# A change to a kernel

A Trainium2 kernel in raw Bass. Each change is traced through the code before it is run; then its result is given, and at the end why.

## The inputs

The reference program's inputs, by name, type and shape:

~~~text
x: float32 [8, 512, 256]
ctx_1024: float32 [8, 512, 256]
mask_Bx16xSxS2_ff0: float32 [8, 16, 512, 512]
L0_attn_Wq_amp: float32 [256, 256]
L0_attn_Wk_amp: float32 [256, 256]
L0_attn_Wq_phi: float32 [256, 256]
L0_attn_Wk_phi: float32 [256, 256]
L0_attn_Wv: float32 [256, 256]
L0_attn_Wo: float32 [256, 256]
L0_attn_score_log_scale: float32 [16]
L0_xattn_W_q: float32 [256, 512]
L0_xattn_W_k: float32 [256, 512]
L0_xattn_W_v: float32 [256, 256]
L0_xattn_W_o: float32 [256, 256]
L0_xattn_lambda_q1: float32 [16, 16]
L0_xattn_lambda_k1: float32 [16, 16]
L0_xattn_lambda_q2: float32 [16, 16]
L0_xattn_lambda_k2: float32 [16, 16]
L0_xattn_rms_scale: float32 [16]
L0_ffn_w_router: float32 [256]
L0_ffn_w_block: float32 [256, 256]
~~~

## The kernel

This version passes the check below. Parts that the changes do not touch are left out, as marked.

~~~python
import numpy as np
from contextlib import ExitStack
import concourse.bass as bass
from concourse import mybir
P = 128
B, S, D, H = 8, 512, 256, 16
DH = D // H
TB = S // P
DC = D // P
F = 2 * DH
TERMS = P // F
VW = DH + 1
HALF = H // 2
BANK = 512
# ... lines 15 to 22 left out
QUADS1, QUADS2 = H // 4, H // 2
GROUPS1, GROUPS2 = 5, 8
G1, G2 = QUADS1 * GROUPS1, QUADS2 * GROUPS2
G = G1 + G2
SLOTS = 7
assert G % SLOTS == 0
SETS = QUADS1 + 2 * QUADS2
def self_place(r, kb):
    p, odd = divmod(r, 2)
    bank, off = [[(0, 0), (1, 0), (2, 0), (1, 384)], [(3, 0), (4, 0), (2, 256), (4, 384)]][odd][kb]
    return 5 * p + bank, off, S - kb * P
# ... lines 34 to 60 stand in the diff
    + [(("attT2", c), ("attT2_sb", c), "X") for c in range(DC)]
    + [(("o1T", 2), ("att1", 2), "S")]
    + [(("wo2", p), ("y2", p), "X") for p in range(2)]
    + [(("o1T", 3), ("att1", 3), "S"), (("k2", 0, 0), ("k2_split", 0), "S")]
# ... lines 65 to 80 stand in the diff
    xT_in=1, x_in=1, ctx_in=1, mask_in0=H, mask_in1=H, out_st=1,
    misc_full=0, scores=G, exps=G, causal=QUADS1 * 10, pv=SETS, oT_sb=QUADS1 + QUADS2, mask_seen=2 * H,
    abs_x=TB, exp_x=TB, ln_x=TB, softplus=TB, v1_sb=TB, sq1=TB, ss1=TB, rs_ln=1, rs=1, rs_scaled=1, amp_n=TB,
    tanh=TB, sin=TB, abs_t=TB, cos=TB, w_cos=TB, w_sin=TB, hi1=4 * TB, lo1=4 * TB, dup1=6 * TB,
    q1_stacked=2 * TB, k1_stacked=2 * TB, den1=QUADS1, rden1=QUADS1, att1=QUADS1,
    attT1_sb=DC, y1=2, stats1=TB, aggr1=TB, ln1_var=1, ln1_rstd=1, x1=TB, x1T_sb=DC,
    k2_hi=2 * TB, k2_split=2 * TB, k2_dup=4 * TB, v2_sb=TB, q2_hi=2 * TB, q2_split=2 * TB, q2_dup=2 * TB,
    q2_stacked=2 * TB, k2_stacked=4 * TB, o2_sb=QUADS2, rden2=1, rden2_lam=1, o2_norm=1, o2_diff=1, o2_sq=1, o2_ms=1,
    rms_ln=1, rms_r=1, att2=1, attT2_sb=DC, y2=2, stats2=TB, aggr2=TB, ln2_var=1, ln2_rstd=1, x2=TB, x2T_sb=DC,
    route=TB, srow_sb=2, gt=2 * TB - 1, eq=TB, cnt_sum=1, rank=1, sel=1, keep=1, half_sel=1,
    h_sb=2, h_sq=1, h_w=1, h_u=1, h_tanh=1, h_g=1, h_gs=TB, y3=TB, stats3=TB, aggr3=TB, ln3_var=1, ln3_rstd=1, out=TB,
# ... lines 92 to 113 left out
    k2_split=TB, q2_split=TB, q2_stacked=TB, k2_stacked=2 * TB, o2_sb=0, rden2=0, rden2_lam=0, o2_norm=0, o2_diff=0,
# ... lines 115 to 124 left out
        number, self.bank, self.claims = {}, {}, {}
        last = {} if wraps is None else {n % 2: (*u[1], u[2], wraps) for n, u in enumerate(uses[-2:])}
        for n, (use, event, side) in enumerate(uses):
# ... lines 128 to 139 left out
        self.it, self.reg, self.off = it, reg, off
    def at(self, n, const=0):
        return self.off * n + const if self.reg is None else self.reg * n + (self.off * n + const)
# ... lines 143 to 146 left out
        self.b0 = Batch(self, reg, B - 1 if order is LAST else 0)
        self.b1 = self.b0 if exact else Batch(self, reg, 0 if order is FIRST else 1)
        self.per = PER_EXACT if exact else PER
def build(nc, t):
    f32, f16, i32 = mybir.dt.float32, mybir.dt.float16, mybir.dt.int32
    ALU, ACT, AX = mybir.AluOpType, mybir.ActivationFunctionType, mybir.AxisListType
    with ExitStack() as ctx:
# ... lines 154 to 157 left out
        sem = {e: ctx.enter_context(nc.semaphore(e)) for e in (*PER, *ROUND, "s_k", "s_q", "c_k", "c_q", "above", "flag_sum", "flag_pe", "flag")}
# ... lines 159 to 164 left out
        w_v2, w_o2, w_ffn = sb("w_v2", [DC, D]), sb("w_o2", [DC, D]), sb("w_ffn", [DC, D])
# ... lines 166 to 173 left out
        xT, x_tok, ctxT = sb("xT", [DC, S]), sb("x_tok", [TB, D]), sb("ctxT", [DC, S])
# ... lines 175 to 182 left out
        vals1, vals2 = sb("vals1", [TB, H, VW]), sb("vals2", [TB, H, VW])
        ex = sb("ex", [SLOTS, 2 * BANK])
# ... lines 185 to 187 left out
        den1, rden1 = sb("den1", [QUADS1, TB, 4]), sb("rden1", [TB, 4])
        att1, att2, att_T = sb("att1", [TB, D]), sb("att2", [TB, D]), sb("att_T", [DC, S])
        x1, x2 = sb("x1", [TB, D]), sb("x2", [TB, D])
        xT2 = sb("xT2", [DC, S])
# ... lines 192 to 196 left out
        ok_t = small[:, S:S + 2 * TB * H]
# ... lines 198 to 204 left out
        flat = lambda a: a.rearrange("p a b -> p (a b)")
        psS = [ps("psS0", 2 * BANK), ps("psS1", 2 * BANK)]
        psO = [ps("psO0", BANK), ps("psO1", BANK)]
        psM = [ps("psM0", BANK), ps("psM1", BANK)]
        def nth(b, event, k=0):
# ... lines 210 to 218 left out
        def bank(b, use):
            return psM[b.it.order.bank[use]]
        def bank16(b, use):
            return bank(b, use)[:, :].bitcast(f16)
        def filled(b, use):
            o = b.it.order
            n = o.base + o.number[use] + 1
            return sem["misc_full"], n if b.it.reg is None else b.it.reg * o.len + n
# ... lines 227 to 231 left out
        def nth_in_round(i, event, k=0):
# ... lines 233 to 244 left out
        nothing = lambda *a: None
# ... lines 246 to 251 left out
        JK = NC4 * S
# ... lines 253 to 265 left out
        def _(sp_):
# ... lines 267 to 292 left out
            def load_ctx(b):
                n = b.at(1)
                sp_.wait_ge(*nth(b, "k2_split", -1))
                sp_.wait_ge(*nth(b, "v2_sb", -1))
                sp_.dma_start(ctxT[:], t["ctxT"][n].rearrange("(c p) s -> p c s", p=P)).then_inc(sem["ctx_in"], 16)
# ... lines 298 to 301 left out
            def load_mask(b, batch, n):
                rows = t["mask"][batch, n // 2].rearrange("(p a) k -> p (a k)", p=P)
# ... lines 304 to 320 stand in the diff
                def mask_round(i, c, qb, r):
                    sp_.wait_ge(*nth_in_round(i, "c_z", -1))
# ... lines 323 to 429 left out
        def _(act):
# ... lines 431 to 453 left out
                                         ).then_inc(sem["exps"], 1)
# ... lines 455 to 467 left out
                nc.scalar.activation(tt[:, a, :], bank(b, ("amp", a))[:, :], ACT.Abs).then_inc(sem["abs_x"], 1)
# ... lines 469 to 472 left out
            def phases(b):
# ... lines 474 to 477 left out
                    nc.scalar.activation(tt[:, a, :], bank(b, ("phi", a))[:, :], ACT.Tanh).then_inc(sem["tanh"], 1)
# ... lines 479 to 488 left out
            def amplitude_rs(b):
                rsqrt(b, flat(rs[:]), flat(ss[:]), 1.0 / DH, SELF_EPS, ("ss1", TB - 1), "rs_ln", "rs")
            def rms(b):
                rsqrt(b, flat(ms2), flat(ms2), 1.0 / DH, RMS_EPS, ("o2_ms", 0), "rms_ln", "rms_r")
            def gelu(b):
                act.wait_ge(*nth(b, "h_sb", 1))
                nc.scalar.activation(g_t, h_t, ACT.Square).then_inc(sem["h_sq"], 1)
                table("sin_tanh")
# ... lines 497 to 524 stand in the diff
                    log_part(b, a)
# ... lines 526 to 531 stand in the diff
            run(act, body)
            if_needed(act, again)
        @block.vector
        def _(dve):
# ... lines 536 to 556 left out
            def scan_mask(b, n):
                dve.wait_ge(*nth(b, f"mask_in{n % 2}", n // 2))
                if n == 0:
                    dve.wait_ge(*nth(b, "bad_max", -1))
                v.tensor_scalar(mask_t[:, n % 2, :], mask_t[:, n % 2, :], 0.0, 0.0, ALU.not_equal, ALU.max,
                                accum_out=mask_bad[:, n:n + 1]).then_inc(sem["mask_seen"], 1)
            def layer_norm_stats(b, a, src, ready, n):
                dve.wait_ge(*nth(b, *ready))
                v.bn_stats(st6[:, n - 1, a, :], src).then_inc(sem[f"stats{n}"], 1)
                dve.wait_ge(*nth(b, f"stats{n}", a))
                hold(dve)
                v.bn_aggr(mv[:, n - 1, a, :], st6[:, n - 1, a, :]).then_inc(sem[f"aggr{n}"], 1)
            def normalise(b, a, dst, src, n, event):
                dve.wait_ge(*nth(b, f"ln{n}_rstd"))
                v.tensor_scalar(dst, src, mv[:, n - 1, a, 0:1], rstd[:, n - 1, a:a + 1], ALU.subtract, ALU.mult
                                ).then_inc(sem[event], 1)
            def heads(half):
                return slice(half * HALF, (half + 1) * HALF)
            def stack(b, use, event, k, dst, scale=None):
                dve.wait_ge(*filled(b, use))
                src = bank16(b, use).rearrange("p (h c) -> p h c", h=HALF)
                if scale is None:
                    v.tensor_copy(dst, src).then_inc(sem[event], 1)
                else:
                    v.tensor_scalar(dst, src, scale, None, ALU.mult).then_inc(sem[event], 1)
            def softplus(b, a):
                dve.wait_ge(*filled(b, ("amp", a)))
                dve.wait_ge(*nth(b, "ln_x", a))
                if a == 0:
# ... lines 586 to 596 stand in the diff
                                ).then_inc(sem["ss1"], 1)
            def scale_rs(b):
                dve.wait_ge(*nth(b, "rs"))
                v.tensor_tensor(rs[:, :, 0:H], rs[:, :, 0:H], head_scale[:].unsqueeze(1).broadcast_to((P, TB, H)),
                                ALU.mult).then_inc(sem["rs_scaled"], 1)
            def split_self(b, half, a):
# ... lines 603 to 605 left out
                def parts(qk):
                    c = qk * D + half * (HALF * DH)
                    src = work[:, 1:3, a, c:c + HALF * DH].rearrange("p w (h d) -> p w h d", d=DH)
                    dst = s[:, qk * HALF:(qk + 1) * HALF].rearrange("p h t (w d) -> p t w h d", w=2)
# ... lines 610 to 618 left out
                v.tensor_copy(s[:, 0:HALF, 1:3, :], s[:, 0:HALF, 0:4:3, :]).then_inc(sem["dup1"], 1)
                dve.wait_ge(*nth(b, "lo1", 2 * n + 1))
                v.tensor_copy(s[:, HALF:, 1, :], s[:, HALF:, 3, :]).then_inc(sem["dup1"], 1)
                v.tensor_copy(s[:, HALF:, 2, :], s[:, HALF:, 0, :]).then_inc(sem["dup1"], 1)
            def stack_self(b, half, a):
                cs = slice(a * P, (a + 1) * P)
                stack(b, ("qT1", half, a), "q1_stacked", half * TB + a, q_st[:, heads(half), cs])
                stack(b, ("kT1", half, a), "k1_stacked", half * TB + a, k_st[:, 0, heads(half), cs])
# ... lines 627 to 632 left out
                v.tensor_tensor(s[:, HALF:, 3, :], src, s[:, HALF:, 0, :], ALU.subtract).then_inc(sem["k2_split"], 1)
# ... lines 634 to 636 left out
            def stack_k2(b, half, a):
                for j in range(2):
                    stack(b, ("kT2", half, a), "k2_stacked", 2 * (half * TB + a) + j,
                          k_st[:, j, heads(half), a * P:(a + 1) * P], half_mask[:, j:j + 1])
# ... lines 641 to 646 left out
                v.tensor_tensor(s[:, 0:HALF, 3, :], src, s[:, 0:HALF, 0, :], ALU.subtract).then_inc(sem["q2_split"], 1)
                dve.wait_ge(*nth(b, "q2_split", n))
                v.tensor_copy(s[:, 0:HALF, 1:3, :], s[:, 0:HALF, 0:4:3, :]).then_inc(sem["q2_dup"], 1)
            def stack_q2(b, half, a):
                stack(b, ("qT2", half, a), "q2_stacked", half * TB + a, q_st[:, heads(half), a * P:(a + 1) * P])
            def evacuate_oT(b, quad):
                dve.wait_ge(*nth(b, "pv", quad if quad < QUADS1 else QUADS1 + 2 * (quad - QUADS1) + 1))
                v.tensor_copy(oT[:, quad % 2, :], psO[quad % 2][:, :]).then_inc(sem["oT_sb"], 1)
# ... lines 655 to 659 left out
                v.tensor_copy(den1[:, q], o[:, :, :, DH]).then_inc(sem["den1"], 1)
# ... lines 661 to 665 left out
                                ).then_inc(sem["att1"], 1)
            def cross_output(b, q):
                dve.wait_ge(*filled(b, ("o2T", q)))
                v.tensor_copy(o2[:, :, 4 * q:4 * q + 4, :],
                              bank(b, ("o2T", q)).rearrange("p (a r c) -> p a r c", a=TB, r=4)[:, :, :, 0:DH + 1]
                              ).then_inc(sem["o2_sb"], 1)
# ... lines 672 to 709 left out
            def to_sbuf(b, name, event, dst):
                for c in range(DC):
                    dve.wait_ge(*filled(b, (name, c)))
                    v.tensor_copy(dst[:, c, :], bank(b, (name, c))[:, :]).then_inc(sem[event], 1)
            def add_residual(b, name, event, dst, residual):
                for p in range(2):
                    dve.wait_ge(*filled(b, (name, p)))
                    v.tensor_tensor(flat(dst[:, 2 * p:2 * p + 2, :]), bank(b, (name, p))[:, :],
                                    flat(residual[:, 2 * p:2 * p + 2, :]), ALU.add).then_inc(sem[event], 1)
            def route_scores(b):
                for a in range(TB):
                    dve.wait_ge(*nth(b, "x2", a))
                    if a:
# ... lines 723 to 729 stand in the diff
                    v.tensor_copy(srow[:, p * 2 * P:(p + 1) * 2 * P], bank(b, ("srow", p))[:, 0:2 * P]
                                  ).then_inc(sem["srow_sb"], 1)
            def hidden(b):
                for p in range(2):
                    dve.wait_ge(*filled(b, ("ffn", p)))
                    v.tensor_copy(h_t[:, p, :], bank(b, ("ffn", p))[:, :]).then_inc(sem["h_sb"], 1)
            def gelu_argument(b):
                dve.wait_ge(*nth(b, "h_sq"))
                v.tensor_scalar(g_t, g_t, GELU_A, 1.0, ALU.mult, ALU.add).then_inc(sem["h_w"], 1)
                dve.wait_ge(*nth(b, "h_w"))
                v.tensor_tensor(u_t, g_t, h_t, ALU.mult).then_inc(sem["h_u"], 1)
            def rank_tokens(b):
                dve.wait_ge(*nth(b, "srow_sb", 1))
# ... lines 743 to 765 left out
            def output(b):
# ... lines 767 to 777 left out
                for a in range(TB):
                    layer_norm_stats(b, a, y[:, a, :], ("y3", a), 3)
                for a in range(TB):
# ... lines 781 to 813 stand in the diff
                if x:
                    evacuate_oT(b0, QUADS1 + QUADS2 - 1)
                    cross_output(b0, QUADS2 - 1)
# ... lines 817 to 832 left out
                if x:
                    mean_squares(b0)
                    rms_norm(b0)
                    to_sbuf(b0, "attT2", "attT2_sb", att_T)
                if s:
                    evacuate_oT(b1, 2)
# ... lines 839 to 890 stand in the diff
            dve.wait_ge(sem["bad_acc"], B)
            v.tensor_scalar(ok_sum[:], ok_sum[:], float(B * TB * 3 * H), None, ALU.not_equal).then_inc(sem["flag_sum"], 1)
# ... lines 893 to 896 left out
            v.tensor_scalar(flag_f[0:1, :], psO[0][0:1, 0:1], FLAGS_FROM, None, ALU.is_gt).then_inc(sem["flag_sum"], 1)
            dve.wait_ge(sem["flag_sum"], 4)
            v.tensor_copy(flag_i[0:1, :], flag_f[0:1, :]).then_inc(sem["flag"], 1)
            def stack32(b, use, event, k0, parts):
                dve.wait_ge(*filled(b, use))
                a = use[2]
                src = bank(b, use).rearrange("p (c s) -> p c s", c=NC4)
                for j, part in enumerate(parts):
                    dst = part[:, 0:JK].rearrange("p (c s) -> p c s", c=NC4)[:, :, a * P:(a + 1) * P]
# ... lines 906 to 960 left out
            def again(it):
# ... lines 962 to 967 stand in the diff
                for a in range(TB):
                    dve.wait_ge(*nth(b, "w_sin", a))
                    for w, event, cols in ((tt, "wk_cos", slice(0, DH)), (sn, "wk_sin", slice(DH, F))):
                        v.tensor_copy(wk[:, :, cols], w[:, a, :].rearrange("p (g d) -> p g d", d=DH)
                                      ).then_inc(sem[event], 1)
                    stack32(b, ("qT1", 0, a), "q1_stacked", a, [q32])
# ... lines 974 to 995 stand in the diff
                rounds(dve, b, cross_chunk, cross_block, cross_round)
# ... lines 997 to 1000 left out
                for a in range(TB):
                    layer_norm_stats(b, a, y[:, a, :], ("y2", a // 2), 2)
# ... lines 1003 to 1009 stand in the diff
                rank_tokens(b)
# ... lines 1011 to 1013 left out
        def _(pe):
            mm = nc.tensor.matmul
            def claim(b, use, waited=None):
# ... lines 1017 to 1020 left out
                event, k, side, crossing = last
# ... lines 1022 to 1033 left out
            def project_block(b, use, srcT, a, w, width, w0=0):
                claim(b, use)
                project(b, use, srcT[:, :, a * P:(a + 1) * P], w, width, w0=w0)
# ... lines 1037 to 1041 left out
            def token_to_feature(b, name, src):
                for c in range(DC):
                    claim(b, (name, c))
                    transpose_blocks(b, (name, c), [src[:, a, c * P:(c + 1) * P] for a in range(TB)], ident[:])
            def out_project(b, name, srcT, w, waited):
                pe.wait_ge(*nth(b, waited, DC - 1))
                for p in range(2):
                    claim(b, (name, p), waited)
# ... lines 1050 to 1072 stand in the diff
            def k2_job(b, half, a):
                pe.wait_ge(*nth(b, "k2_dup", 2 * (half * TB + a) + 1))
                staged(b, "kT2", half, a, 1)
            def project_k2(b, half, a):
                if half == 0 and a == 0:
                    pe.wait_ge(*nth(b, "ctx_in"))
                project_block(b, ("k2", half, a), ctxT, a, w_k2, D, w0=half * D)
            def project_q2(b, half, a):
                project_block(b, ("q2", half, a), xT2, a, w_q2, D, w0=half * D)
            def scores_ready(b, g):
                pe.wait_ge(*nth(b, "exps", g - 2))
            def untranspose(b, use, quad):
                pe.wait_ge(*nth(b, "oT_sb", quad))
                claim(b, use)
                transpose_blocks(b, use, [oT[:, quad % 2, a * P:(a + 1) * P] for a in range(TB)], ident[:])
            def self_scores(b, q, groups):
                blocks = [[] for _ in range(2 * GROUPS1)]
# ... lines 1090 to 1093 left out
                for g in groups:
# ... lines 1095 to 1100 left out
                    for half in range(2):
                        for r, kb, off, w in blocks[2 * g + half]:
                            h = 4 * q + r
                            i = mm(psS[n % 2][:, half * BANK + off:half * BANK + off + w],
                                   k_st[:, 0, h, kb * P:(kb + 1) * P], q_st[:, h, kb * P:S], start=True, stop=True,
                                   skip_group_check=True)
                    i.then_inc(sem["scores"], 1)
            def self_values(b, q):
# ... lines 1109 to 1112 left out
                for kb in range(TB):
                    for r in range(4):
# ... lines 1115 to 1117 left out
                        i = mm(psO[q % 2][32 * r:32 * r + VW, kb * P:S], vals1[:, kb, 4 * q + r, :],
                               ex[:, (q * GROUPS1 + g) % SLOTS, c:c + w], start=(kb == 0), stop=(kb == TB - 1),
                               skip_group_check=True)
                i.then_inc(sem["pv"], 1)
            def cross_group(b, n):
                q, rest = divmod(n - G1, GROUPS2)
                pair, stream = divmod(rest, 4)
                h, j = 2 * q + stream // 2, stream % 2
                if rest == 0 and q % (QUADS2 // 2) == 0:
                    half = q // (QUADS2 // 2)
                    pe.wait_ge(*nth(b, "q2_stacked", half * TB + TB - 1))
                    pe.wait_ge(*nth(b, "k2_stacked", 2 * (half * TB + TB) - 1))
                scores_ready(b, n)
                for half in range(2):
                    kb = 2 * pair + half
# ... lines 1133 to 1153 stand in the diff
                    if p == 0:
                        pe.wait_ge(*nth(b, "route", TB - 1))
                    transpose_blocks(b, ("srow", p), [route[:, a:a + 1].broadcast_to((P, P))
                                                      for a in range(2 * p, 2 * p + 2)], ident[:])
            pe.wait_ge(const_in, 16 * N_CONST)
            pe.wait_ge(pool_const, POOL_CONST)
# ... lines 1160 to 1188 stand in the diff
                    untranspose(b0, ("o2T", QUADS2 - 1), QUADS1 + QUADS2 - 1)
                if s:
# ... lines 1191 to 1214 left out
                if s:
# ... lines 1216 to 1218 left out
                    pe.wait_ge(*nth(b1, "att1", QUADS1 - 1))
                    token_to_feature(b1, "attT1", att1)
                    k2_job(b1, 0, 0)
# ... lines 1222 to 1246 stand in the diff
            def transpose32(b, a, n):
                for name, h0 in (("qT" + n, 0), ("kT" + n, H)):
# ... lines 1249 to 1269 left out
            def cross_round(i, c, qb, r):
# ... lines 1271 to 1274 left out
                ins.then_inc(sem["c_scores"], 1)
                exact_values(i, c, r, "c", vals2)
# ... lines 1277 to 1284 stand in the diff
                    transpose32(b, a, "1")
                pe.wait_ge(*nth(b, "k1_stacked", TB - 1))
                pe.wait_ge(*nth(b, "v1_sb", TB - 1))
                rounds(pe, b, nothing, lambda bq, c, qb: pe.wait_ge(sem["s_q"], bq + 1), self_round)
                pe.wait_ge(sem["s_out"], b.reg * (H * TB) + H * TB)
# ... lines 1290 to 1294 left out
                for a in range(TB):
# ... lines 1296 to 1298 left out
                    pe.wait_ge(*nth(b, "q2_split", a))
                    transpose32(b, a, "2")
                pe.wait_ge(*nth(b, "k2_stacked", 2 * TB - 1))
                rounds(pe, b, nothing, lambda bq, c, qb: pe.wait_ge(sem["c_q"], bq + 1), cross_round)
                pe.wait_ge(*nth(b, "att2"))
                token_to_feature(b, "attT2", att2)
                out_project(b, "wo2", att_T, w_o2, "attT2_sb")
# ... lines 1306 to 1312 stand in the diff
           L0_xattn_lambda_q1, L0_xattn_lambda_k1, L0_xattn_lambda_q2, L0_xattn_lambda_k2, L0_xattn_rms_scale,
           L0_ffn_w_router, L0_ffn_w_block):
# ... lines 1315 to 1340 left out
~~~

## The check

Each version is built for the chip and then run in the instruction-level simulator with its race detector on. The run must end, and the outputs must be finite and agree with the reference within bounds. A version can fail by a data race, a semaphore race, a deadlock, NaN or inf, wrong values, a read of memory that it has not written, or a refusal by the build. The simulator fills memory that was never written with NaN and refuses most reads of bytes that still belong to an earlier tile.

## Change 1, to the kernel above

~~~diff
--- before.py
+++ after.py
@@ -34,27 +34,46 @@
 def set_of(g):
     return g // GROUPS1 if g < G1 else QUADS1 + (g - G1) // 4
 STEPS = 2 * QUADS2
-def step_uses(m):
+CUT = TB
+AMP_STEP = CUT + 1
+PHI_STEP = AMP_STEP + TB + 1
+JOB_STEP = STEPS - TB
+def late_uses(m):
     uses = []
-    if m and m % 2 == 0:
-        uses += [(("o2T", m // 2 - 1), ("o2_sb", m // 2 - 1), "X")]
-    if 1 <= m <= TB:
-        a = m - 1
-        uses += [(("qT2", 1, a), ("q2_stacked", TB + a), "X"), (("kT2", 1, a), ("k2_stacked", 2 * (TB + a) + 1), "X")]
-    if m < TB:
-        uses += [(("k2", 1, m), ("k2_split", TB + m), "X"), (("q2", 1, m), ("q2_split", TB + m), "X")]
-    if TB <= m < 2 * TB:
-        uses += [(("amp", m - TB), ("softplus", m - TB), "S"), (("v1", m - TB), ("v1_sb", m - TB), "S")]
+    if m % 2:
+        uses += [(("o2T", (m - 3) // 2), ("o2_sb", (m - 3) // 2), "X")]
+    if AMP_STEP < m <= AMP_STEP + TB:
+        uses += [(("v1", m - AMP_STEP - 1), ("v1_sb", m - AMP_STEP - 1), "S")]
+    if AMP_STEP <= m < AMP_STEP + TB:
+        uses += [(("amp", m - AMP_STEP), ("softplus", m - AMP_STEP), "S")]
     if m == PHI_STEP:
-        uses += [(("phi", a), ("tanh", a), "S") for a in range(TB)]
-    if m >= STEPS - TB:
-        uses += job_uses(0, m - STEPS + TB)
+        uses += [(("phi", a), ("tanh", a), "S") for a in range(2)]
+    if m == PHI_STEP + 1:
+        uses += [(("phi", a), ("tanh", a), "S") for a in range(2, TB)]
+    if m >= JOB_STEP:
+        uses += job_uses(0, m - JOB_STEP)
     return uses
 def job_uses(half, a):
     return [(("qT1", half, a), ("q1_stacked", half * TB + a), "S"), (("kT1", half, a), ("k1_stacked", half * TB + a), "S")]
-PHI_STEP = 9
+def early_uses(m):
+    uses = []
+    if m == 3:
+        uses += [(("o2T", 0), ("o2_sb", 0), "S")]
+    if m:
+        uses += [(("qT2", 1, m - 1), ("q2_stacked", TB + m - 1), "S")]
+    uses += [(("k2", 1, m), ("k2_split", TB + m), "S")]
+    if m:
+        uses += [(("kT2", 1, m - 1), ("k2_stacked", 2 * (TB + m - 1) + 1), "S")]
+    uses += [(("q2", 1, m), ("q2_split", TB + m), "S")]
+    if m == 0:
+        uses += [(("x2T", c), ("x2T_sb", c), "X") for c in range(DC)]
+    if m == 1:
+        uses += [(("srow", p), ("srow_sb", p), "X") for p in range(2)]
+    if m == 2:
+        uses += [(("ffn", p), ("h_sb", p), "X") for p in range(2)]
+    return uses
 LOOP_USES = (
-    [u for m in range(STEPS) for u in step_uses(m)]
+    [u for m in range(CUT, STEPS) for u in late_uses(m)]
     + [(("o2T", QUADS2 - 1), ("o2_sb", QUADS2 - 1), "X")] + job_uses(1, 0)
     + [(("o1T", 0), ("att1", 0), "S")] + [u for a in range(1, TB) for u in job_uses(1, a)]
     + [(("o1T", 1), ("att1", 1), "S")]
@@ -65,16 +84,17 @@
     + [(("attT1", c), ("attT1_sb", c), "S") for c in range(DC)]
     + [(("kT2", 0, 0), ("k2_stacked", 1), "S"), (("k2", 0, 1), ("k2_split", 1), "S")]
     + [(("wo1", p), ("y1", p), "S") for p in range(2)]
-    + [(("kT2", 0, 1), ("k2_stacked", 3), "S")]
-    + [(("x2T", c), ("x2T_sb", c), "X") for c in range(DC)]
-    + [(("srow", p), ("srow_sb", p), "X") for p in range(2)]
-    + [(("ffn", p), ("h_sb", p), "X") for p in range(2)]
-    + [u for a in (2, 3) for u in ((("k2", 0, a), ("k2_split", a), "S"), (("kT2", 0, a), ("k2_stacked", 2 * a + 1), "S"))]
+    + [(("kT2", 0, 1), ("k2_stacked", 3), "S"), (("k2", 0, 2), ("k2_split", 2), "S")]
+    + [(("v2", a), ("v2_sb", a), "S") for a in range(TB)]
+    + [(("kT2", 0, 2), ("k2_stacked", 5), "S"), (("k2", 0, 3), ("k2_split", 3), "S")]
     + [(("x1T", c), ("x1T_sb", c), "S") for c in range(DC)]
-    + [(("v2", a), ("v2_sb", a), "S") for a in range(TB)]
+    + [(("kT2", 0, 3), ("k2_stacked", 7), "S")]
     + [(("q2", 0, 0), ("q2_split", 0), "S")]
-    + [u for a in range(1, TB) for u in ((("q2", 0, a), ("q2_split", a), "S"), (("qT2", 0, a - 1), ("q2_stacked", a - 1), "S"))]
+    + [u for a in range(1, TB) for u in (
+        (("q2", 0, a), ("q2_split", a), "S"), (("qT2", 0, a - 1), ("q2_stacked", a - 1), "S"))]
     + [(("qT2", 0, TB - 1), ("q2_stacked", TB - 1), "S")]
+    + [u for m in range(CUT) for u in early_uses(m)]
+    + [(("qT2", 1, TB - 1), ("q2_stacked", 2 * TB - 1), "S"), (("kT2", 1, TB - 1), ("k2_stacked", 4 * TB - 1), "S")]
 )
 assert len(LOOP_USES) % 2 == 0 and {u[2] for u in LOOP_USES[-2:]} == {"S"}
 PER = dict(
@@ -304,17 +324,14 @@
                 sp_.wait_ge(*nth(b, "mask_seen", n - 2))
                 sp_.dma_start(mask_t[:, n % 2, :], rows[:, (n % 2) * 2 * S:(n % 2 + 1) * 2 * S]
                               ).then_inc(sem[f"mask_in{n % 2}"], 16)
-            CTX_TILE = 10
             def body(it):
                 if it.s:
                     load_x(it.b1)
-                    if not it.x:
-                        load_ctx(it.b1)
-                batch = it.b0.at(1)
-                for n in range(2 * H if it.x else 0):
-                    if n == CTX_TILE and it.s:
-                        load_ctx(it.b1)
-                    load_mask(it.b0, batch, n)
+                    load_ctx(it.b1)
+                for n in range(2 * CUT, 2 * H if it.x else 0):
+                    load_mask(it.b0, it.b0.at(1), n)
+                for n in range(2 * CUT if it.s else 0):
+                    load_mask(it.b1, it.b1.at(1), n)
                 if it.x:
                     store(it.b0)
             def again(it):
@@ -497,28 +514,41 @@
                 act.wait_ge(*nth(b, "h_u", 0))
                 nc.scalar.activation(u_t, u_t, ACT.Tanh, scale=GELU_C).then_inc(sem["h_tanh"], 1)
                 table("exp_ln")
+            def to_sbuf(b, name, event, dst):
+                for c in range(DC):
+                    act.wait_ge(*filled(b, (name, c)))
+                    nc.scalar.activation(dst[:, c, :], bank(b, (name, c))[:, :], ACT.Copy).then_inc(sem[event], 1)
+            def cross_values(b):
+                for a in range(TB):
+                    act.wait_ge(*filled(b, ("v2", a)))
+                    nc.scalar.activation(vals2[:, a, :, 0:DH], bank(b, ("v2", a))[:, 0:D].rearrange(
+                        "p (h d) -> p h d", d=DH), ACT.Copy).then_inc(sem["v2_sb"], 1)
             def body(it):
+                x, s, b0, b1 = it.x, it.s, it.b0, it.b1
                 cross_scale = DH ** -0.5
-                for m in range(STEPS):
+                for m in range(CUT, STEPS):
                     g = G1 + 4 * m
-                    if it.x:
-                        exps(it.b0, range(g, g + 2), cross_scale)
-                    if it.s and TB < m <= 2 * TB:
-                        log_part(it.b1, m - TB - 1)
-                    if it.x:
-                        exps(it.b0, range(g + 2, g + 4), cross_scale)
-                    if it.s and m == PHI_STEP:
-                        phases(it.b1)
-                    if it.s and m == PHI_STEP + 1:
-                        amplitude_rs(it.b1)
-                if it.s:
-                    exps(it.b1, range(3 * GROUPS1), 1.0)
-                if it.x:
-                    rms(it.b0)
-                if it.s:
-                    exps(it.b1, range(3 * GROUPS1, G1), 1.0)
-                if it.x:
-                    gelu(it.b0)
+                    if x:
+                        exps(b0, range(g, g + 1), cross_scale)
+                    if s and AMP_STEP < m <= AMP_STEP + TB:
+                        log_part(b1, m - AMP_STEP - 1)
+                    if x:
+                        exps(b0, range(g + 1, g + 4), cross_scale)
+                    if s and m == PHI_STEP:
+                        amplitude_rs(b1)
+                        phases(b1)
+                if s:
+                    exps(b1, range(3 * GROUPS1), 1.0)
+                if x:
+                    rms(b0)
+                if s:
+                    exps(b1, range(3 * GROUPS1, G1), 1.0)
+                    to_sbuf(b1, "attT1", "attT1_sb", att_T)
+                    cross_values(b1)
+                    to_sbuf(b1, "x1T", "x1T_sb", xT2)
+                    exps(b1, range(G1, G1 + 4 * CUT), cross_scale)
+                if x:
+                    gelu(b0)
             def again(it):
                 b = it.b1
                 for a in range(TB):
@@ -526,6 +556,9 @@
                 phases(b)
                 amplitude_rs(b)
                 rounds(act, b, nothing, nothing, self_exp)
+                to_sbuf(b, "attT1", "attT1_sb", att_T)
+                to_sbuf(b, "x1T", "x1T_sb", xT2)
+                cross_values(b)
                 rounds(act, b, nothing, nothing, cross_exp)
                 rms(b)
                 gelu(b)
@@ -586,11 +619,10 @@
                     dve.wait_ge(*nth(b, "y3", -1 if b.it.exact else -1 - TB))
                 v.scalar_tensor_tensor(sp[:, a, :], bank(b, ("amp", a))[:, :], 0.0, tt[:, a, :], ALU.max, ALU.add
                                        ).then_inc(sem["softplus"], 1)
-                values(b, a, "v1", vals1)
-            def values(b, a, name, vals):
-                dve.wait_ge(*filled(b, (name, a)))
-                v.tensor_copy(vals[:, a, :, 0:DH], bank(b, (name, a))[:, 0:D].rearrange("p (h d) -> p h d", d=DH)
-                              ).then_inc(sem[name + "_sb"], 1)
+            def self_attention_values(b, a):
+                dve.wait_ge(*filled(b, ("v1", a)))
+                v.tensor_copy(vals1[:, a, :, 0:DH], bank(b, ("v1", a))[:, 0:D].rearrange("p (h d) -> p h d", d=DH)
+                              ).then_inc(sem["v1_sb"], 1)
             def sum_squares(b, a):
                 dve.wait_ge(*nth(b, "sq1", a))
                 v.tensor_reduce(ss[:, a, :], sn[:, a, :].rearrange("p (g d) -> p g d", d=DH), AX.X, ALU.add
@@ -723,7 +755,7 @@
                         dve.wait_ge(*nth(b, "route", a - 1))
                     v.scalar_tensor_tensor(junk[:, 0:D], x2[:, a, :], 1.0, w_route[:], ALU.mult, ALU.mult,
                                            accum_out=route[:, a:a + 1]).then_inc(sem["route"], 1)
-            srow = att_T[:, 0, :]
+            srow = flat(att1[:])[:, 0:S]
             def row_of_scores(b):
                 for p in range(2):
                     dve.wait_ge(*filled(b, ("srow", p)))
@@ -781,33 +813,29 @@
                     normalise(b, a, y[:, a, :], y[:, a, :], 3, "out")
             def body(it):
                 x, s, b0, b1 = it.x, it.s, it.b0, it.b1
-                for m in range(STEPS):
-                    if x and m and m % 2 == 0:
-                        evacuate_oT(b0, QUADS1 + m // 2 - 1)
+                for m in range(CUT, STEPS):
+                    if s and AMP_STEP < m <= AMP_STEP + TB:
+                        softplus(b1, m - AMP_STEP - 1)
+                    if s and m > JOB_STEP:
+                        stack_self(b1, 0, m - JOB_STEP - 1)
+                    if x and m % 2:
+                        cross_output(b0, (m - 3) // 2)
+                    if s and AMP_STEP < m <= AMP_STEP + TB:
+                        self_attention_values(b1, m - AMP_STEP - 1)
+                    if s and AMP_STEP + 2 <= m < AMP_STEP + 2 + TB:
+                        sum_squares(b1, m - AMP_STEP - 2)
+                    if s and m == PHI_STEP + 1:
+                        scale_rs(b1)
+                    if s and m == JOB_STEP:
+                        split_self(b1, 0, 0)
+                        split_self(b1, 0, 1)
+                    if s and m > JOB_STEP:
+                        a = m - JOB_STEP + 1
+                        split_self(b1, a // TB, a % TB)
                     if x:
                         scan_mask(b0, 2 * m)
-                    if s and TB < m <= 2 * TB:
-                        softplus(b1, m - TB - 1)
-                    if s and TB + 2 <= m < 2 * TB + 2:
-                        sum_squares(b1, m - TB - 2)
-                    if s and m == PHI_STEP + 2:
-                        scale_rs(b1)
-                    if s and m == STEPS - TB:
-                        split_self(b1, 0, 0)
-                        split_self(b1, 0, 1)
-                    if s and m > STEPS - TB:
-                        a = m - (STEPS - TB) - 1
-                        stack_self(b1, 0, a)
-                        split_self(b1, (a + 2) // TB, (a + 2) % TB)
-                    if x and m and m % 2 == 0:
-                        cross_output(b0, m // 2 - 1)
-                    if x and 1 <= m <= TB:
-                        stack_q2(b0, 1, m - 1)
-                        stack_k2(b0, 1, m - 1)
-                    if x and m < TB:
-                        split_k2(b0, 1, m)
-                        split_q2(b0, 1, m)
-                    if x:
+                        if m % 2 == 0:
+                            evacuate_oT(b0, QUADS1 + m // 2 - 1)
                         scan_mask(b0, 2 * m + 1)
                 if s:
                     stack_self(b1, 0, TB - 1)
@@ -839,52 +867,67 @@
                     self_output(b1, 2)
                 if x:
                     add_residual(b0, "wo2", "y2", y, x1)
-                    for a in range(TB):
-                        layer_norm_stats(b0, a, y[:, a, :], ("y2", a // 2), 2)
                 if s:
                     evacuate_oT(b1, 3)
                     self_output(b1, 3)
                     split_k2(b1, 0, 0)
-                    to_sbuf(b1, "attT1", "attT1_sb", att_T)
-                    check_den(b1, 0, den1[:].rearrange("p q a r -> p (q a r)"), ok_t[:, 0:H * TB])
                 if x:
                     for a in range(TB):
-                        normalise(b0, a, x2[:, a, :], y[:, a, :], 2, "x2")
-                if s:
+                        layer_norm_stats(b0, a, y[:, a, :], ("y2", a // 2), 2)
+                if s:
+                    check_den(b1, 0, den1[:].rearrange("p q a r -> p (q a r)"), ok_t[:, 0:H * TB])
                     stack_k2(b1, 0, 0)
                     split_k2(b1, 0, 1)
-                if x:
-                    route_scores(b0)
-                if s:
                     dve.wait_ge(*nth(b1, "x_in"))
                     add_residual(b1, "wo1", "y1", x_tok, x_tok)
                     for a in range(TB):
                         layer_norm_stats(b1, a, x_tok[:, a, :], ("y1", a // 2), 1)
                     stack_k2(b1, 0, 1)
-                if x:
-                    to_sbuf(b0, "x2T", "x2T_sb", xT2)
-                    row_of_scores(b0)
-                    hidden(b0)
-                if s:
                     for a in range(TB):
                         normalise(b1, a, x1[:, a, :], x_tok[:, a, :], 1, "x1")
                     split_k2(b1, 0, 2)
                     stack_k2(b1, 0, 2)
                     split_k2(b1, 0, 3)
                 if x:
-                    gelu_argument(b0)
+                    for a in range(TB):
+                        normalise(b0, a, x2[:, a, :], y[:, a, :], 2, "x2")
                 if s:
                     stack_k2(b1, 0, 3)
-                    to_sbuf(b1, "x1T", "x1T_sb", xT2)
-                    for a in range(TB):
-                        values(b1, a, "v2", vals2)
                     split_q2(b1, 0, 0)
                     for a in range(1, TB):
                         split_q2(b1, 0, a)
                         stack_q2(b1, 0, a - 1)
                     stack_q2(b1, 0, TB - 1)
                 if x:
-                    rank_tokens(b0)
+                    route_scores(b0)
+                for m in range(CUT):
+                    if s:
+                        if m == 3:
+                            cross_output(b1, 0)
+                        if m:
+                            stack_q2(b1, 1, m - 1)
+                        split_k2(b1, 1, m)
+                        if m:
+                            stack_k2(b1, 1, m - 1)
+                        split_q2(b1, 1, m)
+                    if x and m == 0:
+                        to_sbuf(b0, "x2T", "x2T_sb", att_T)
+                    if x and m == 1:
+                        row_of_scores(b0)
+                    if x and m == 2:
+                        hidden(b0)
+                    if s:
+                        scan_mask(b1, 2 * m)
+                        if m == 2:
+                            evacuate_oT(b1, QUADS1)
+                        scan_mask(b1, 2 * m + 1)
+                    if x and m == 1:
+                        rank_tokens(b0)
+                if s:
+                    stack_q2(b1, 1, TB - 1)
+                    stack_k2(b1, 1, TB - 1)
+                if x:
+                    gelu_argument(b0)
                     output(b0)
             run(dve, body)
             dve.wait_ge(sem["ok_acc"], HEAD + B * PER["ok_acc"])
@@ -962,6 +1005,7 @@
                 b = it.b1
                 for a in range(TB):
                     softplus(b, a)
+                    self_attention_values(b, a)
                 for a in range(TB):
                     sum_squares(b, a)
                 scale_rs(b)
@@ -974,22 +1018,18 @@
                     stack32(b, ("kT1", 0, a), "k1_stacked", a, [k32[:, 0:JK]])
                 dve.wait_ge(*nth(b, "k1_stacked", TB - 1))
                 rounds(dve, b, self_chunk, self_block, self_round)
-                to_sbuf(b, "attT1", "attT1_sb", att_T)
                 dve.wait_ge(*nth(b, "x_in"))
                 add_residual(b, "wo1", "y1", x_tok, x_tok)
                 for a in range(TB):
                     layer_norm_stats(b, a, x_tok[:, a, :], ("y1", a // 2), 1)
                 for a in range(TB):
                     normalise(b, a, x1[:, a, :], x_tok[:, a, :], 1, "x1")
-                to_sbuf(b, "x1T", "x1T_sb", xT2)
                 for a in range(TB):
                     for use, part, event in ((("k2", 0, a), slice(H, 2 * H), "k2_split"),
                                              (("q2", 0, a), slice(0, H), "q2_split")):
                         dve.wait_ge(*filled(b, use))
                         v.tensor_copy(wk[:, part, :], bank(b, use).rearrange("p (h f) -> p h f", f=F)
                                       ).then_inc(sem[event], 1)
-                        if part.start:
-                            values(b, a, "v2", vals2)
                     stack32(b, ("qT2", 0, a), "q2_stacked", a, [q32])
                     stack32(b, ("kT2", 0, a), "k2_stacked", 2 * a, [k32[:, j * JK:(j + 1) * JK] for j in range(2)])
                 dve.wait_ge(*nth(b, "k2_stacked", 2 * TB - 1))
@@ -1003,7 +1043,7 @@
                 for a in range(TB):
                     normalise(b, a, x2[:, a, :], y[:, a, :], 2, "x2")
                 route_scores(b)
-                to_sbuf(b, "x2T", "x2T_sb", xT2)
+                to_sbuf(b, "x2T", "x2T_sb", att_T)
                 row_of_scores(b)
                 hidden(b)
                 gelu_argument(b)
@@ -1050,23 +1090,27 @@
                     for e in range(2):
                         a = 2 * p + e
                         project(b, (name, p), srcT[:, :, a * P:(a + 1) * P], w, D, e * D, last=(e == 1))
-            def amplitudes_and_values(b, a):
+            def amplitudes(b, a):
                 if a == 0:
                     pe.wait_ge(*nth(b, "xT_in"))
                 project_block(b, ("amp", a), xT, a, w_amp, 2 * D)
+            def self_attention_values(b, a):
                 project_block(b, ("v1", a), xT, a, w_v1, D)
-            def phases(b):
-                for a in range(TB):
+            def phases(b, blocks):
+                for a in blocks:
                     project_block(b, ("phi", a), xT, a, w_phi, 2 * D)
             def staged(b, name, half, a, kind):
                 claim(b, (name, half, a))
                 transpose_blocks(b, (name, half, a),
                                  [stag[:, a % 2, kind * HALF + h].rearrange("p t f -> p (t f)") for h in range(HALF)],
                                  ident16[:], f16)
-            def self_job(b, half, a):
-                pe.wait_ge(*nth(b, "dup1", 3 * (half * TB + a) + 2))
-                staged(b, "qT1", half, a, 0)
-                staged(b, "kT1", half, a, 1)
+            def self_job(b, half, a, kinds=(0, 1)):
+                if 0 in kinds:
+                    pe.wait_ge(*nth(b, "dup1", 3 * (half * TB + a)))
+                    staged(b, "qT1", half, a, 0)
+                if 1 in kinds:
+                    pe.wait_ge(*nth(b, "dup1", 3 * (half * TB + a) + 2))
+                    staged(b, "kT1", half, a, 1)
             def q2_job(b, half, a):
                 pe.wait_ge(*nth(b, "q2_dup", half * TB + a))
                 staged(b, "qT2", half, a, 0)
@@ -1133,21 +1177,36 @@
                     i = mm(psS[n % 2][:, half * BANK:(half + 1) * BANK], k_st[:, j, h, kb * P:(kb + 1) * P],
                            q_st[:, h, :], start=True, stop=True)
                 i.then_inc(sem["scores"], 1)
-            def cross_values(b, m):
+            def cross_values(b, m, half):
                 q, pair = divmod(m, 2)
                 g0 = G1 + 4 * m
-                pe.wait_ge(*nth(b, "exps", g0 + 3))
-                if pair == 0:
-                    pe.wait_ge(*nth(b, "oT_sb", QUADS1 + q - 2))
-                if m == 0:
-                    pe.wait_ge(*nth(b, "v2_sb", TB - 1))
-                for half in range(2):
-                    kb = 2 * pair + half
-                    for stream in range(4):
-                        i = mm(psO[q % 2][32 * stream:32 * stream + VW, :], vals2[:, kb, 2 * q + stream // 2, :],
-                               ex[:, (g0 + stream) % SLOTS, half * BANK:(half + 1) * BANK],
-                               start=(kb == 0), stop=(kb == TB - 1), skip_group_check=True)
-                i.then_inc(sem["pv"], 1)
+                if half == 0:
+                    pe.wait_ge(*nth(b, "exps", g0 + 3))
+                    if pair == 0:
+                        pe.wait_ge(*nth(b, "oT_sb", QUADS1 + q - 2))
+                    if m == 0:
+                        pe.wait_ge(*nth(b, "v2_sb", TB - 1))
+                kb = 2 * pair + half
+                for stream in range(4):
+                    i = mm(psO[q % 2][32 * stream:32 * stream + VW, :], vals2[:, kb, 2 * q + stream // 2, :],
+                           ex[:, (g0 + stream) % SLOTS, half * BANK:(half + 1) * BANK],
+                           start=(kb == 0), stop=(kb == TB - 1), skip_group_check=True)
+                if half == 1:
+                    i.then_inc(sem["pv"], 1)
+            def cross_step(b, m, between=nothing, after=nothing):
+                g = G1 + 4 * m
+                if b is not None:
+                    cross_group(b, g)
+                between()
+                if b is not None:
+                    cross_group(b, g + 1)
+                    if m:
+                        cross_values(b, m - 1, 0)
+                    cross_group(b, g + 2)
+                    if m:
+                        cross_values(b, m - 1, 1)
+                    cross_group(b, g + 3)
+                after()
             def score_row(b):
                 for p in range(2):
                     claim(b, ("srow", p))
@@ -1160,29 +1219,30 @@
             pe.wait_ge(dve_const, DVE_CONST)
             def body(it):
                 x, s, b0, b1 = it.x, it.s, it.b0, it.b1
-                for m in range(STEPS):
-                    for stream in range(4 if x else 0):
-                        cross_group(b0, G1 + 4 * m + stream)
-                        if stream == 1 and m:
-                            cross_values(b0, m - 1)
-                    if x and m and m % 2 == 0:
-                        untranspose(b0, ("o2T", m // 2 - 1), QUADS1 + m // 2 - 1)
-                    if x and 1 <= m <= TB:
-                        q2_job(b0, 1, m - 1)
-                        k2_job(b0, 1, m - 1)
-                    if x and m < TB:
-                        project_k2(b0, 1, m)
-                        project_q2(b0, 1, m)
-                    if s and TB <= m < 2 * TB:
-                        amplitudes_and_values(b1, m - TB)
-                    if s and m == PHI_STEP:
-                        phases(b1)
-                    if s and m >= STEPS - TB:
-                        self_job(b1, 0, m - STEPS + TB)
+                for m in range(CUT, STEPS):
+                    def between():
+                        if x and m % 2:
+                            q = (m - 3) // 2
+                            untranspose(b0, ("o2T", q), QUADS1 + q)
+                        if s and m == PHI_STEP + 1:
+                            phases(b1, range(2, TB))
+                        if s and m >= JOB_STEP:
+                            self_job(b1, 0, m - JOB_STEP, (0,))
+                    def after():
+                        if s and AMP_STEP < m <= AMP_STEP + TB:
+                            self_attention_values(b1, m - AMP_STEP - 1)
+                        if s and AMP_STEP <= m < AMP_STEP + TB:
+                            amplitudes(b1, m - AMP_STEP)
+                        if s and m == PHI_STEP:
+                            phases(b1, range(2))
+                        if s and m >= JOB_STEP:
+                            self_job(b1, 0, m - JOB_STEP, (1,))
+                    cross_step(b0 if x else None, m, between, after)
                 if s:
                     self_scores(b1, 0, range(2))
                 if x:
-                    cross_values(b0, STEPS - 1)
+                    cross_values(b0, STEPS - 1, 0)
+                    cross_values(b0, STEPS - 1, 1)
                 if s:
                     self_scores(b1, 0, range(2, GROUPS1))
                 if x:
@@ -1222,25 +1282,44 @@
                     project_k2(b1, 0, 1)
                     out_project(b1, "wo1", att_T, w_o1, "attT1_sb")
                     k2_job(b1, 0, 1)
-                if x:
-                    pe.wait_ge(*nth(b0, "x2", TB - 1))
-                    token_to_feature(b0, "x2T", x2)
-                    score_row(b0)
-                    out_project(b0, "ffn", xT2, w_ffn, "x2T_sb")
-                if s:
-                    for a in range(2, TB):
-                        project_k2(b1, 0, a)
-                        k2_job(b1, 0, a)
+                    project_k2(b1, 0, 2)
+                    for a in range(TB):
+                        project_block(b1, ("v2", a), ctxT, a, w_v2, D)
+                    k2_job(b1, 0, 2)
+                    project_k2(b1, 0, 3)
                     pe.wait_ge(*nth(b1, "x1", TB - 1))
                     token_to_feature(b1, "x1T", x1)
-                    for a in range(TB):
-                        project_block(b1, ("v2", a), ctxT, a, w_v2, D)
+                    k2_job(b1, 0, 3)
                     pe.wait_ge(*nth(b1, "x1T_sb", DC - 1))
                     project_q2(b1, 0, 0)
                     for a in range(1, TB):
                         project_q2(b1, 0, a)
                         q2_job(b1, 0, a - 1)
                     q2_job(b1, 0, TB - 1)
+                for m in range(CUT):
+                    def between():
+                        if s:
+                            if m == 3:
+                                untranspose(b1, ("o2T", 0), QUADS1)
+                            if m:
+                                q2_job(b1, 1, m - 1)
+                            project_k2(b1, 1, m)
+                    def after():
+                        if s:
+                            if m:
+                                k2_job(b1, 1, m - 1)
+                            project_q2(b1, 1, m)
+                        if x and m == 0:
+                            pe.wait_ge(*nth(b0, "x2", TB - 1))
+                            token_to_feature(b0, "x2T", x2)
+                        if x and m == 1:
+                            score_row(b0)
+                        if x and m == 2:
+                            out_project(b0, "ffn", att_T, w_ffn, "x2T_sb")
+                    cross_step(b1 if s else None, m, between, after)
+                if s:
+                    q2_job(b1, 1, TB - 1)
+                    k2_job(b1, 1, TB - 1)
             run(pe, body)
             pe.wait_ge(sem["flag_sum"], 3)
             mm(psO[0][0:1, 0:1], bad[:], ones1[:], start=True, stop=True).then_inc(sem["flag_pe"], 1)
@@ -1277,8 +1356,9 @@
             def again(it):
                 b = it.b1
                 for a in range(TB):
-                    amplitudes_and_values(b, a)
-                phases(b)
+                    amplitudes(b, a)
+                    self_attention_values(b, a)
+                phases(b, range(TB))
                 for a in range(TB):
                     pe.wait_ge(*nth(b, "wk_cos", a))
                     pe.wait_ge(*nth(b, "wk_sin", a))
@@ -1306,7 +1386,7 @@
                 pe.wait_ge(*nth(b, "x2", TB - 1))
                 token_to_feature(b, "x2T", x2)
                 score_row(b)
-                out_project(b, "ffn", xT2, w_ffn, "x2T_sb")
+                out_project(b, "ffn", att_T, w_ffn, "x2T_sb")
             if_needed(pe, again)
 def kernel(x, ctx_1024, mask_Bx16xSxS2_ff0, L0_attn_Wq_amp, L0_attn_Wk_amp, L0_attn_Wq_phi, L0_attn_Wk_phi, L0_attn_Wv,
            L0_attn_Wo, L0_attn_score_log_scale, L0_xattn_W_q, L0_xattn_W_k, L0_xattn_W_v, L0_xattn_W_o,
~~~

### Trace

1. Diff in order.
- Use lists: `step_uses` becomes `late_uses` (m=4..15) and `early_uses` (m=0..3). With CUT=4, AMP_STEP=5, PHI_STEP=10 and JOB_STEP=12, this touches banks psM0/psM1 and `misc_full`.
- SP: `load_ctx` moves to the front; mask tiles 8..31 of b0 come first, then 0..7 of b1.
- ACT: takes over the attT1, x1T and v2 copies, adds the early exps of b1, and runs gelu last.
- DVE: the step loop is split; `srow` moves from `att_T` to `att1`; x2T goes to `att_T`.
- PE: `cross_values` is split by half, `self_job` by kind, and ffn reads `att_T`.
- Exact path: the same moves between ACT and DVE.

2. Does the PE claim order match the lists?
- m=5: `between` gives o2T 1 and `after` gives amp 0; the list is the same.
- m=6: v1 0, amp 1.
- m=10: phi 0, phi 1. m=11: o2T 4, phi 2, phi 3.
- m=13: o2T 5, qT1, kT1.
- Early m=1: qT2(1,0), k2(1,1), kT2(1,0), q2(1,1), srow 0, srow 1. Early m=3: o2T 0, qT2, k2, kT2, q2.

All match. o2T indices are 0 (early), 1..6 (odd m), 7 (tail). The multiset of uses is unchanged, so the printed even-length assert holds, and the last two uses have side "S".

3. Seventeen uses changed from X to S. Counting S alone: 20 late uses, then 22, 23, 29, 30 up to o1T 1; 33 at k2(0,0), 50 at kT2(0,3), 58 at the last half-0 qT2, 75 at the end. That is odd, where the old order had 58. `last = {n % 2: ...}` takes the penultimate use as bank 0. If the first order numbered its S uses alone from 0, its final kT2 would sit in bank 0 and qT2 in bank 1, and the first loop claims would wait on swapped events. Can o2T 1 overwrite kT2(1,3) while it is read? `untranspose` first does `pe.wait_ge(*nth(b, "oT_sb", quad))` with quad 5. That evacuation is issued on DVE at m=4, after `stack_k2(b1, 1, TB - 1)` of the preceding iteration. The Trainium skill's PSUM page calls the VectorE queue strict FIFO, and the evacuation's increment stands behind both half-mask copies. amp 0 follows on PE and is covered too. Such a swap would be harmless on the printed lines. The last order has 17 X uses, also odd; the exact pass begins only after the flag chain. Whether the left-out lines assert on this parity is not visible.

4. Exp ring: G1=20, G=84, 7 slots. Global order stays 0..83 per batch, now cut at 36. Group 4m+3 of the cross part reuses the slot of cross group 4m-4, in set m-1. PE issues set m-1's second half after group 4m+2 and before 4m+3. Group 4m+2 needs exps of 4m, whose slot belonged to set m-2, so no cycle. At m=3 the exps of the last early group need pv of set 2, issued in step 3. Set 3 is issued by step 4 of the next iteration, where b0 is that batch. The exact slot wait is in left-out lines, but the counts it indexes are unchanged.

5. PSUM psO and oT. `evacuate_oT` for cross quad q comes at m=2q+2, waiting pv of step 2q+1, issued in PE step 2q+2. The transpose follows at m=2q+3. Rewriting oT slot q%2 waits on a pv later in PE order than the transpose of q-2. Cross pair 0 waits `oT_sb` of q-2. At early m=1, that is quad 2 of self attention, already evacuated.

6. att_T has several tenants. ACT writes attT1 after `filled`, whose PE transposes follow the wo2 matmuls reading attT2. wo1 waits `attT1_sb`. DVE writes x2T after `filled(x2T)`, behind wo1 on PE. ffn waits `x2T_sb` in `out_project`. The next attT2 comes behind ffn on PE. Each overwrite is therefore reached through a PE completion; matmuls complete in program order according to the Trainium skill's TensorE page.

7. `srow = flat(att1[:])[:, 0:S]` is 512 of 1024 columns. att1 of b1 is last read by the attT1 transposes, ahead of the srow transposes on PE. Next `self_output` follows `rank_tokens` and `output` on DVE. xT2 no longer holds x2T; its x1T is read by both q2 halves before the next x1T fill. vals2 is written by ACT after v2 projections that follow b0's last `cross_values`.

8. k_st/q_st: half 1 is stacked during early steps on heads 8..15, while groups m=0..3 read heads 0..3; self scores of those heads are earlier on PE. At m=13 `stack_self(b1, 0, 0)` writes heads 0..7 while cross reads heads 12 upward. stag slots: split_k2(1,2) at m=2 follows stack_k2(1,0) at m=1; split_q2(1,2) likewise.

9. `self_job` q now waits dup1 3n only. That copy writes parts 1:3 of the q rows from parts 0 and 3; the k rows still wait 3n+2. The waits before the first dup are left out; its increment follows the q-side reads in any case. Counts: 8 jobs × 3 = 24 = `6 * TB`.

10. Deadlock around the phases. At m=10 ACT waits ss1 3, which DVE issues at m=10 before its evacuation. ACT then waits phi 2, issued by PE at m=11 after a group needing exps of m=10, all before `phases`. phi 3 needs `o2_sb` 4, DVE's first action at m=11. At m=12 PE waits dup1; DVE runs split_self before its evacuation. At m=13 o2T 5 needs q1_stacked 0, DVE's first action there. No cycle.

11. Early deadlock: DVE `gelu_argument` follows all its early steps; ACT gelu follows all early exps; PE needs neither. x1 and route_scores precede their PE waits. Is `scan_mask(b1, 0)` waiting `bad_max` of b0 safe? The producer is left out. If it followed `output(b0)`, a hang would result, but no printed line places it there, and all 32 b0 scans finish by m=15.

12. Masks: SP order 8..31 (b0), then 0..7 (b1), equals scan order. `load_ctx` waits the last k2_split and v2_sb of the prior batch, both now in the earlier iteration. ACT Copy reads PSUM and writes SBUF, which is legal.

13. Exact path: ACT copies attT1, x1T, v2 in a feasible order; claims wait the same named events, and counts are unchanged. Buffer growth is nil.

14. Forecast: a pass. The riskiest access is the first loop-iteration psM claim after the odd-length first order, closed by the `oT_sb` wait in `untranspose`. Residual doubt lies in the left-out `bad_max` producer and scratch aliases of the gelu tiles.

Verdict before the run: it passes the check (chance of passing: 73 in 100).

### Result

The version passed the check.

## Why change 1 passed

A near version deadlocked:

~~~text
DeadlockException: Deadlock detected!
simulate(): machine quiescent with 14 timeline(s) still parked — deadlock:
  Core 0: PE waits for DVE, DVE waits for PE.
  The program has branches, so an instruction said to be still to come may never run.
  Core 0: PE is stuck at I-6015 (Matmult, kernel.py:1075): q1_stacked (Sem133) is 8 and must be >= 9. DVE I-3034 (TensorCopy, kernel.py:612) would add 1, but comes 2 instructions after I-3030, where DVE is stuck; 11 more instructions would add to it.
[cut]
~~~

From that version to this one:

~~~diff
--- before.py
+++ after.py
@@ -620,4 +620,5 @@
                 v.scalar_tensor_tensor(sp[:, a, :], bank(b, ("amp", a))[:, :], 0.0, tt[:, a, :], ALU.max, ALU.add
                                        ).then_inc(sem["softplus"], 1)
+            def self_attention_values(b, a):
                 dve.wait_ge(*filled(b, ("v1", a)))
                 v.tensor_copy(vals1[:, a, :, 0:DH], bank(b, ("v1", a))[:, 0:D].rearrange("p (h d) -> p h d", d=DH)
@@ -814,8 +815,12 @@
                 x, s, b0, b1 = it.x, it.s, it.b0, it.b1
                 for m in range(CUT, STEPS):
+                    if s and AMP_STEP < m <= AMP_STEP + TB:
+                        softplus(b1, m - AMP_STEP - 1)
+                    if s and m > JOB_STEP:
+                        stack_self(b1, 0, m - JOB_STEP - 1)
                     if x and m % 2:
                         cross_output(b0, (m - 3) // 2)
                     if s and AMP_STEP < m <= AMP_STEP + TB:
-                        softplus(b1, m - AMP_STEP - 1)
+                        self_attention_values(b1, m - AMP_STEP - 1)
                     if s and AMP_STEP + 2 <= m < AMP_STEP + 2 + TB:
                         sum_squares(b1, m - AMP_STEP - 2)
@@ -826,7 +831,6 @@
                         split_self(b1, 0, 1)
                     if s and m > JOB_STEP:
-                        a = m - JOB_STEP - 1
-                        stack_self(b1, 0, a)
-                        split_self(b1, (a + 2) // TB, (a + 2) % TB)
+                        a = m - JOB_STEP + 1
+                        split_self(b1, a // TB, a % TB)
                     if x:
                         scan_mask(b0, 2 * m)
@@ -1002,4 +1006,5 @@
                 for a in range(TB):
                     softplus(b, a)
+                    self_attention_values(b, a)
                 for a in range(TB):
                     sum_squares(b, a)
~~~

The riskiest place is `m == 13`, where `PE` must reuse a misc bank still owned by batch `b1`.

`late_uses` lists qT1 0 and kT1 0 at step 12, then o2T 5 first at step 13. The two banks alternate (`n % 2`), so the claim for o2T 5 must wait for the use two places back: qT1 0, event `q1_stacked`.

Only `stack_self(b1, 0, 0)` supplies that increment, and `DVE` issues it in its own step 13. In this version it stands first, ahead of `cross_output(b0, (m - 3) // 2)`, so the bank is freed before `DVE` waits for o2T 5. Step 15 repeats the pattern with qT1 2 and o2T 6.

The near version called `stack_self` after `cross_output`. Its message shows `q1_stacked` at 8, which is one batch's `2 * TB`, with `PE` needing 9 and the increment two instructions past the point where `DVE` is stuck. That point is likely the wait in `cross_output` for o2T 5: the message names no event for I-3030. `PE` could not fill o2T 5 before the stack, and `DVE` could not reach the stack before o2T 5.

The deciding rule comes from the code and the message: an engine whose in-order program frees a bank must do so before waiting on the bank's next filling.

The trace in hindsight. The forecast was right. Step 10 decided it: "At m=13 o2T 5 needs q1_stacked 0, DVE's first action there" names exactly the pair that deadlocked in the near version. The recounts hold: 75 S uses and 17 X uses, 17 uses moved from X to S, 24 `dup1` increments, and the ring cut at group 36. Step 3 rested on a guess about how the first order numbers its banks, and on the unprinted body of `claim`; step 4 left the slot wait to left-out lines; step 11 left the `bad_max` producer open. The pass settles that no hang arises there and that the build accepts the odd counts. It settles nothing about a chip.

To carry over. When bank uses of two interleaved batches are reordered over two alternating banks, find for each claim the use two places back, and check that the engine that issues that release does so before any wait of its own on the new filling.
